# A change to a kernel

A Trainium2 kernel in raw Bass. Each change is traced through the code before it is run; then its result is given, and at the end why.

## The inputs

From the reference program:

~~~python
kernel_name = 'mk_macaron_d1_jaxref_r8_261d13'
~~~

The reference program's inputs, by name, type and shape:

~~~text
L0_attn_resid: float32 [4, 1024, 128]
L0_attn_W_Q: float32 [128, 16, 64]
L0_attn_W_K: float32 [128, 16, 64]
L0_attn_W_V: float32 [128, 16, 64]
L0_attn_W_out: float32 [64, 16, 128]
L0_attn_b_out: float32 [128]
L0_ffn_wqkv: float32 [2, 128, 1536]
L0_ffn_q_scale: float32 [2, 64]
L0_ffn_k_scale: float32 [2, 64]
L0_ffn_wo: float32 [2, 512, 128]
L0_ffn_ln_g: float32 [2, 128]
L0_ffn_ln_b: float32 [2, 128]
L0_ffn_w1: float32 [2, 128, 682]
L0_ffn_b1: float32 [2, 682]
L0_ffn_w2: float32 [2, 341, 128]
L0_ffn_b2: float32 [2, 128]
~~~

## The kernel

This version passes the check below. Parts that the changes do not touch are left out, as marked.

~~~python
from contextlib import ExitStack
import concourse.bass as bass
from concourse import mybir
F32 = mybir.dt.float32
BF16 = mybir.dt.bfloat16
ACT = mybir.ActivationFunctionType
ALU = mybir.AluOpType
AX = mybir.AxisListType
P = 128
BANK = 512
GROUP = BANK // P
LN_EPS = 1e-5
NORM_FLOOR = 1e-24
MASKED = -1e30
def build_program(nc, x_in, wq_t, wk_t, wv, w_out, b_out, wqkv, qk_scale, wo, ln_g, ln_b,
                  w1, b1, w2, b2, rot_cos, rot_sin, local_mask, not_first, causal_mask, identity,
                  out):
    B, TOKENS, DIM = x_in.shape
    T = TOKENS // P
    DEPTH, _, INNER3 = wqkv.shape
    INNER = INNER3 // 3
    DH = qk_scale.shape[3]
    HEADS = INNER // DH
    PAIRS = HEADS // 2
    HID = w2.shape[1]
    HC = (HID + P - 1) // P
    HROWS = [min(P, HID - P * j) for j in range(HC)]
    NT = DEPTH * T
    W = P // 2
    AH = wq_t.shape[1]
    ADH = wq_t.shape[0]
    APAIRS = AH // 2
    CAUSAL_SCALE = float(ADH) ** -0.5
    assert DIM == P and DH == W and ADH == W and B * P == BANK and INNER == BANK
    with ExitStack() as ctx:
        def sb(name, shape, dt=F32, at=ctx):
            return at.enter_context(nc.sbuf_tensor(name, shape, dt))
        def sem(name):
            return ctx.enter_context(nc.semaphore(name))
# ... lines 40 to 90 left out
        wq_sb = sb("wq_sb", [ADH, AH, P], at=causal)
        wk_sb = sb("wk_sb", [ADH, AH, P], at=causal)
        m_sb = sb("m_sb", [P, AH, P], at=causal)
# ... lines 94 to 108 left out
        def bank(name, n=1):
            return ctx.enter_context(nc.psum_tensor(name, [P, n * BANK], F32))
        ps_qk = bank("ps_qk", 2)
        ps_v = bank("ps_v")
        ps_t = bank("ps_t")
        ps_s = bank("ps_s", 2)
# ... lines 115 to 122 left out
        names = """bias_in ln_stats ln_aggr ln_veps ln_rstd ln_out
            a_copied a_turned h_lo h_ready qk_made v_made squared summed clamped normed_r qk_normed
            rot_sin_done rot_cos_done rotated q_turned k_turned q_ready k_kept k_ready v_kept v_ready
            s_made max_ready exp_done rinv_ready p_ready p_turned pt_ready z_made z_ready o_made
            y1_ready t1_made h2_lo h2_ready t2_made c_stats c_agg c_eps c_rstd hn_ready t3_made
            hn_t_ready w1_copied gv_made gelu_done u_done w2_made bias_added y2_done
            m_made m_ready ca_stats ca_aggr ca_veps ca_rstd ca_xn ca_turned ca_xn_t m_copied
            ca_proj ca_q_ready ca_v_ready ca_s ca_max ca_exp ca_pt ca_pt_dve ca_pt_act ca_pv
            ca_rinv_ready ca_r_made ca_rt_ready ca_z_ready ca_o ca_x_added""".split()
        S = {n: sem(n) for n in names}
        def wait(eng, s, n):
            if not isinstance(n, int) or n > 0:
                eng.wait_ge(s, n)
        def stack(eng, body):
            body(0, True, False, False, True)
            body(1, True, True, False, True)
            body(2, True, True, True, True)
            with eng.Fori(3, NT - 1) as i:
                body(i, True, True, True, True)
            body(NT - 1, True, True, True, False)
            body(NT, False, True, True, False)
            body(NT + 1, False, False, True, False)
        def pe_stack(pe, p):
            def turn_tile(i):
                step = NT * p + i
                pe.wait_ge(S["a_copied"], 16 * step + 16)
                wait(pe, S["v_ready"], step * B)
                for b in range(B):
                    mm = pe.transpose(ps_v[:, P * b:P * b + P], a_in[:, b, :], ident[:])
                mm.then_inc(S["a_turned"], 1)
            def body(i, a, b_, c, more):
                step = NT * p + i
                nA, nB, mC = step * B, (step - 1) * B, step - 2
                def scores(k):
                    pe.wait_ge(S["q_ready"], nB + k + 1)
                    pe.wait_ge(S["k_ready"], nB + k + 1)
                    wait(pe, S["exp_done"], nB + k)
                    if k == 0:
                        wait(pe, S["u_done"], (step - 2) * HC)
                    for g in range(HEADS // GROUP):
                        pe.matmul(ps_s[:, BANK * g:BANK * g + BANK], ident_bf[:],
                                  lmask[:, i - 1, :].unsqueeze(1).broadcast_to([P, GROUP, P]),
                                  start=True, stop=False, skip_group_check=True)
                    for h in range(HEADS):
                        keys = k_t[:, k, h // 2, :, :]
                        for w in range(2):
                            mm = pe.matmul(ps_s[W * w:W * w + W, P * h:P * h + P],
                                           q_t[:, k, h, W * w:W * w + W],
                                           keys[:, 0:2, :] if w else keys[:, 0:3:2, :],
                                           start=False, stop=True, skip_group_check=True)
                    mm.then_inc(S["s_made"], 1)
                def project_qk(k):
                    if k == 0:
                        pe.wait_ge(S["h_ready"], step + 1)
                        wait(pe, S["u_done"], (step - 2) * HC)
                    wait(pe, S["qk_normed"], nA + k)
                    for c_ in range(2):
                        mm = pe.matmul(ps_qk[:, INNER * c_:INNER * c_ + INNER], h_t[:, k, 0:P],
                                       wqkv_sb[:, i // T, INNER * c_:INNER * c_ + INNER],
                                       start=True, stop=True)
                    mm.then_inc(S["qk_made"], 1)
                def turn_probs(k):
                    pe.wait_ge(S["p_ready"], nB + k + 1)
                    wait(pe, S["y1_ready"], nB + k)
                    if a and k:
                        wait(pe, S["k_ready"], nA + k)
                    else:
                        wait(pe, S["k_ready"], min(nA, NT * (p + 1) * B) if isinstance(nA, int) else nA)
                    for h in range(HEADS):
                        dst = (ps_w, ps_z)[h // GROUP]
                        mm = pe.transpose(dst[:, P * (h % GROUP):P * (h % GROUP) + P],
                                          probs[:, k % 2, h, :], ident[:])
                    mm.then_inc(S["p_turned"], 1)
                def values(k):
                    pe.wait_ge(S["pt_ready"], nB + k + 1)
                    pe.wait_ge(S["v_ready"], nB + k + 1)
                    for h in range(HEADS):
                        r = W * (h % 2)
                        for w in range(2):
                            v = (v_mix, v_cur)[w]
                            mm = pe.matmul(ps_z[r:r + W, P * (h // 2) + W * w:P * (h // 2) + W * w + W],
                                           v[:, k, DH * h:DH * h + DH], probs_t[:, h, W * w:W * w + W],
                                           start=True, stop=True, skip_group_check=True)
                    mm.then_inc(S["z_made"], 1)
                def project_v(k):
                    wait(pe, S["v_ready"], nA + k)
                    pe.matmul(ps_v[:, :], h_t[:, k, 0:P], wqkv_sb[:, i // T, 2 * INNER:3 * INNER],
                              start=True, stop=True).then_inc(S["v_made"], 1)
# ... lines 211 to 224 left out
                def project_out(k):
                    pe.wait_ge(S["z_ready"], nB + k + 1)
                    for j in range(PAIRS):
                        mm = pe.matmul(ps_w[:, 0:P], z_t[:, j, :], wo_sb[:, (i - 1) // T, j, :],
                                       start=(j == 0), stop=(j == PAIRS - 1))
                    mm.then_inc(S["o_made"], 1)
                def c_turn(src, ready, need, made):
                    pe.wait_ge(S[ready], need)
                    for b in range(B):
                        mm = pe.transpose(ps_t[:, P * b:P * b + P], src[:, b, 0:P], ident[:])
                    mm.then_inc(S[made], 1)
# ... lines 236 to 251 left out
                def narrow():
                    if a:
                        pe.wait_ge(S["q_ready"], nA + B)
                    pe.wait_ge(S["u_done"], (mC + 1) * HC)
                    for b in range(B):
                        for j in range(HC):
                            mm = pe.matmul(ps_t[:, P * b:P * b + P], u_t[0:HROWS[j], j, P * b:P * b + P],
                                           w2_sb[0:HROWS[j], (i - 2) // T, j, :],
                                           start=(j == 0), stop=(j == HC - 1))
                    mm.then_inc(S["w2_made"], 1)
# ... lines 262 to 301 left out
            def shift(src, dst, lo_done, done, count, i):
                wait(act, S[done], count)
                sc.activation(dst[W:P, :, 0], dst[W:P, :, P], ACT.Copy, scale=notfirst[W:P, bass.ds(i, 1)])
                sc.copy(dst[0:W, :, 0:P], src[0:W, :].rearrange("p (b t) -> p b t", b=B))\
                  .then_inc(S[lo_done], 1)
                act.wait_ge(S[lo_done], count + 1)
                sc.copy(dst[W:P, :, 1:P + 1], src[W:P, :].rearrange("p (b t) -> p b t", b=B))\
                  .then_inc(S[done], 1)
            def shift_tile(i):
                act.wait_ge(S["a_turned"], NT * p + i + 1)
                shift(ps_v, h_t, "h_lo", "h_ready", NT * p + i, i)
# ... lines 313 to 315 left out
                def gelu(j):
                    two = (ps_s, ps_qk, ps_s)[j]
                    act.wait_ge(S["gv_made"], mC * HC + j + 1)
                    if j == 0:
                        wait(act, S["w2_made"], mC)
                    sc.activation(u_t[0:HROWS[j], j, :], two[0:HROWS[j], BANK:2 * BANK], ACT.Gelu,
                                  bias=b1_col[0:HROWS[j], bass.ds((i - 2) // T, 1), 1, j])\
                      .then_inc(S["gelu_done"], 1)
# ... lines 324 to 377 left out
                def gate(j):
                    two = (ps_s, ps_qk, ps_s)[j]
                    dve.wait_ge(S["gelu_done"], mC * HC + j + 1)
                    v.scalar_tensor_tensor(u_t[0:HROWS[j], j, :], two[0:HROWS[j], 0:BANK],
                                           b1_col[0:HROWS[j], bass.ds((i - 2) // T, 1), 0, j],
                                           u_t[0:HROWS[j], j, :], ALU.add, ALU.mult)\
                     .then_inc(S["u_done"], 1)
# ... lines 385 to 496 left out
        def pool_enter(pool, p):
            with pool.Fori(0, T) as t:
                n = T * p + t
                pool.wait_ge(S["ln_aggr"], n + 1)
                nc.gpsimd.tensor_tensor(veps[:, 0:B], mv[:, 0:B, 1], eps_t[:, 0:B], ALU.add)\
                  .then_inc(S["ln_veps"], 1)
                pool.wait_ge(S["ln_veps"], n + 1)
                nc.gpsimd.tensor_tensor(rstd[:, 0:B], veps[:, 0:B], minus_half[:, 0:B], ALU.pow)\
                  .then_inc(S["ln_rstd"], 1)
        def pool_stack(pool, p):
            g = nc.gpsimd
            def body(i, a, b_, c, more):
# ... lines 509 to 516 left out
                for k in range(B + 1):
                    if a and k:
                        pool.wait_ge(S["rot_cos_done"], nA + k)
                        g.tensor_tensor(qkr[:, :, :, :], qn[:, :, :, :], qkr[:, :, :, :], ALU.add)\
                         .then_inc(S["rotated"], 1)
                    if c and k == 1:
                        pool.wait_ge(S["c_agg"], mC + 1)
                        g.tensor_tensor(veps[:, 0:B], mv[:, 0:B, 1], eps_t[:, 0:B], ALU.add).then_inc(S["c_eps"], 1)
                        pool.wait_ge(S["c_eps"], mC + 1)
                        g.tensor_tensor(rstd[:, 0:B], veps[:, 0:B], minus_half[:, 0:B], ALU.pow)\
                         .then_inc(S["c_rstd"], 1)
                    if a and k < B:
                        pool.wait_ge(S["clamped"], nA + k + 1)
                        wait(pool, S["qk_normed"], nA + k)
                        g.tensor_tensor(rn[:, :], ss[:, :], minus_half[:, :], ALU.pow)\
                         .then_inc(S["normed_r"], 1)
                    if b_ and k < B:
                        pool.wait_ge(S["rinv_ready"], nB + k + 1)
                        g.tensor_tensor(probs[:, k % 2, :, :], probs[:, k % 2, :, :],
                                        rinv[:, k % 2, :].unsqueeze(2).broadcast_to([P, HEADS, P]),
                                        ALU.mult).then_inc(S["p_ready"], 1)
            stack(pool, body)
        HALF = T // 2
        UNITS = 2 * T
        assert HALF == GROUP and T * P == 2 * BANK
        def groups(i):
            return (i + GROUP) // GROUP
        def groups_before(i, h=0, g=0):
            return sum(2 * groups(m) for m in range(i)) + h * groups(i) + g
        EV = groups_before(T) // 2
        def causal(eng, start, pair_body, flush):
            with eng.Fori(0, B) as b:
                start(b, APAIRS * b)
                pair_body(b, 0, APAIRS * b, 0, True, False)
                with eng.Fori(0, (APAIRS - 2) // 2) as j:
                    pair_body(b, 2 * j + 1, APAIRS * b + 2 * j + 1, 1, True, True)
                    pair_body(b, 2 * j + 2, APAIRS * b + 2 * j + 2, 0, True, True)
                pair_body(b, APAIRS - 1, APAIRS * b + APAIRS - 1, 1, False, True)
                flush(b, APAIRS * b + APAIRS)
        def pe_causal(pe):
            pe.wait_ge(heads_loaded, 16 * 4)
            for h in range(AH):
                dst = (ps_qk, ps_s)[h // (2 * GROUP)]
                c0 = P * (h % (2 * GROUP))
                mm = pe.matmul(dst[:, c0:c0 + P], wq_sb[:, h, :], wk_sb[:, h, :], start=True, stop=True)
            mm.then_inc(S["m_made"], 1)
            def scores(n, par, i, h, tail):
                dst = (ps_qk, ps_s)[h]
                if i == 0:
                    pe.wait_ge(S["ca_q_ready"], 4 * n + 4)
                if i or tail:
                    pe.wait_ge(S["ca_exp"], UNITS * n + 2 * i + h - 1)
                keys = (i + 1) * P
                for c0 in range(0, keys, BANK):
                    c1 = min(keys, c0 + BANK)
                    pe.matmul(dst[:, c0:c1], qm[:, par, h, P * i:P * i + P], xn_t[:, c0:c1],
                              start=True, stop=c1 < keys, skip_group_check=True)
                pe.matmul(dst[:, P * i:P * i + P], ident_bf[:], cmask[:], start=False, stop=True,
                          skip_group_check=True).then_inc(S["ca_s"], 1)
            def turn(n, i, h):
                pe.wait_ge(S["ca_exp"], UNITS * n + 2 * i + h + 1)
                for g in range(groups(i)):
                    k = groups_before(i, h, g)
                    dst, read = ((ps_v, "ca_pt_dve"), (ps_t, "ca_pt_act"))[k % 2]
                    pe.wait_ge(S[read], EV * n + k // 2)
                    for kt in range(GROUP * g, min(i + 1, GROUP * g + GROUP)):
                        mm = pe.transpose(dst[:, P * (kt % GROUP):P * (kt % GROUP) + P],
                                          ca_p[:, i % 2, h, P * kt:P * kt + P], ident[:])
                    mm.then_inc(S["ca_pt"], 1)
            def values(n, par, i):
                k = groups_before(i + 1)
                pe.wait_ge(S["ca_pt_dve"], EV * n + (k + 1) // 2)
                pe.wait_ge(S["ca_pt_act"], EV * n + k // 2)
                if i == 0:
                    pe.wait_ge(S["ca_v_ready"], 2 * n + 2)
                if i % HALF == 0:
                    pe.wait_ge(S["ca_z_ready"], 2 * n + i // HALF)
                for kt in range(i + 1):
                    for h in range(2):
                        mm = pe.matmul(ps_z[W * h:W * h + W, P * (i % HALF):P * (i % HALF) + P],
                                       va[:, par, kt, W * h:W * h + W], ca_pt[:, i % 2, h, kt, :],
                                       start=(kt == 0), stop=(kt == i), skip_group_check=True)
                mm.then_inc(S["ca_pv"], 1)
            def spread_inverses(n, half):
                pe.wait_ge(S["ca_rinv_ready"], 2 * n + half + 1)
                for i in range(HALF * half, HALF * half + HALF):
                    mm = pe.transpose(ps_w[:, P * (i % HALF):P * (i % HALF) + P],
                                      ca_rinv[:, i % HALF, :, :], ident[:])
                mm.then_inc(S["ca_r_made"], 1)
            def project_out(n, pair, half):
                pe.wait_ge(S["ca_z_ready"], 2 * n + half + 1)
                for i in range(HALF):
                    mm = pe.matmul(ps_w[:, P * i:P * i + P], ca_z[:, P * i:P * i + P],
                                   wout_sb[:, pair, :], start=True, stop=True)
                mm.then_inc(S["ca_o"], 1)
            def project(n, pair, par, g):
                if g == 0:
                    pe.wait_ge(S["m_copied"], 16 * n + 16)
                if g < 4:
                    mm = pe.matmul(ps_w[:, :], m_cur[:, par, g // 2, :],
                                   xn_t[:, BANK * (g % 2):BANK * (g % 2) + BANK], start=True, stop=True)
                else:
                    for kt in range(GROUP * (g - 4), GROUP * (g - 3)):
                        mm = pe.matmul(ps_w[:, P * (kt % GROUP):P * (kt % GROUP) + P],
                                       xn_t[:, P * kt:P * kt + P],
                                       wv_sb[:, bass.ds(pair * P, P)], start=True, stop=True)
                mm.then_inc(S["ca_proj"], 1)
            def start(b, n):
                pe.wait_ge(S["m_ready"], 2)
                pe.wait_ge(S["ca_exp"], UNITS * n)
                pe.wait_ge(S["ca_xn"], b + 1)
                for t in range(T):
                    mm = pe.transpose(ps_qk[:, P * t:P * t + P], xn[:, t, :], ident[:])
                mm.then_inc(S["ca_turned"], 1)
                pe.wait_ge(S["ca_xn_t"], b + 1)
                for g in range(6):
                    if g == 0:
                        pe.wait_ge(S["ca_x_added"], 2 * n)
                    elif g < 5:
                        pe.wait_ge(S["ca_q_ready"], 4 * n + g)
                    else:
                        pe.wait_ge(S["ca_v_ready"], 2 * n + 1)
                    project(n, 0, 0, g)
            def pair_body(b, pair, n, par, ahead, tail):
                for i in range(T):
                    if i == 3 and ahead:
                        pe.wait_ge(S["ca_x_added"] if tail else S["ca_v_ready"], 2 * n if tail else 2 * n + 2)
                        project(n + 1, pair + 1, 1 - par, 0)
                    if i == 4 and ahead:
                        pe.wait_ge(S["ca_q_ready"], 4 * n + 5)
                        project(n + 1, pair + 1, 1 - par, 1)
                    for h in range(2):
                        scores(n, par, i, h, tail)
                        if i:
                            turn(n, i - 1, h)
                        elif tail:
                            turn(n - 1, T - 1, h)
                        if i == 7 and h == 0 and ahead:
                            pe.wait_ge(S["ca_q_ready"], 4 * n + 8)
                            project(n + 1, pair + 1, 1 - par, 4)
                    if i == 0 and tail:
                        values(n - 1, 1 - par, T - 2)
                    if i == 1 and tail:
                        values(n - 1, 1 - par, T - 1)
                        pe.wait_ge(S["ca_v_ready"], 2 * n + 2)
                        spread_inverses(n - 1, 1)
                    if i == 2 and tail:
                        project_out(n - 1, pair - 1, 1)
                    if i == 6:
                        project_out(n, pair, 0)
                    if i >= 2:
                        values(n, par, i - 2)
                    if i == 4 and ahead:
                        pe.wait_ge(S["ca_q_ready"], 4 * n + 6)
                        project(n + 1, pair + 1, 1 - par, 2)
                    if i == 5:
                        pe.wait_ge(S["ca_q_ready"] if ahead else S["ca_x_added"], 4 * n + 7 if ahead else 2 * n)
                        spread_inverses(n, 0)
                    if i == 6 and ahead:
                        pe.wait_ge(S["ca_x_added"], 2 * n + 1)
                        project(n + 1, pair + 1, 1 - par, 3)
                    if i == 7 and ahead:
                        pe.wait_ge(S["ca_v_ready"], 2 * n + 3)
                        project(n + 1, pair + 1, 1 - par, 5)
            def flush(b, n):
                for h in range(2):
                    turn(n - 1, T - 1, h)
                values(n - 1, 1, T - 2)
                values(n - 1, 1, T - 1)
                pe.wait_ge(S["ca_x_added"], 2 * n - 1)
                spread_inverses(n - 1, 1)
                project_out(n - 1, APAIRS - 1, 1)
            causal(pe, start, pair_body, flush)
        def act_causal(act):
            sc = nc.scalar
            act.wait_ge(S["m_made"], 1)
            sc.copy(m_sb[:, 0:2 * GROUP, :], ps_qk[:, :]).then_inc(S["m_ready"], 1)
            def evacuate(n, i, h):
                for g in range(groups(i)):
                    k = groups_before(i, h, g)
                    if k % 2:
                        act.wait_ge(S["ca_pt"], 2 * EV * n + k + 1)
                        k1 = min(i + 1, GROUP * g + GROUP)
                        sc.copy(ca_pt[:, i % 2, h, GROUP * g:k1, :], ps_t[:, 0:P * (k1 - GROUP * g)])\
                          .then_inc(S["ca_pt_act"], 1)
            def q_out(n, par, g):
                act.wait_ge(S["ca_proj"], 6 * n + g + 1)
                sc.activation(qm[:, par, g // 2, BANK * (g % 2):BANK * (g % 2) + BANK], ps_w[:, :],
                              ACT.Copy, scale=CAUSAL_SCALE).then_inc(S["ca_q_ready"], 1)
            def spread_out(n, half):
                act.wait_ge(S["ca_r_made"], 2 * n + half + 1)
                sc.copy(ca_rt[:, :], ps_w[:, :]).then_inc(S["ca_rt_ready"], 1)
            def start(b, n):
                act.wait_ge(S["ca_turned"], b + 1)
                sc.copy(xn_t[:, :], ps_qk[:, :]).then_inc(S["ca_xn_t"], 1)
                for g in range(4):
                    q_out(n, 0, g)
            def pair_body(b, pair, n, par, ahead, tail):
                for i in range(T):
                    for h in range(2):
                        act.wait_ge(S["ca_max"], UNITS * n + 2 * i + h + 1)
                        sc.activation(ca_p[:, i % 2, h, 0:(i + 1) * P], (ps_qk, ps_s)[h][:, 0:(i + 1) * P],
                                      ACT.Exp, bias=ca_nmax[:, par, i, h:h + 1],
                                      accum_out=ca_rsum[:, par, i, h:h + 1]).then_inc(S["ca_exp"], 1)
                        if i == 3 and h == 0 and ahead:
                            q_out(n + 1, 1 - par, 0)
                        if i == 4 and h == 0 and ahead:
                            q_out(n + 1, 1 - par, 1)
                        if i:
                            evacuate(n, i - 1, h)
                        elif tail:
                            evacuate(n - 1, T - 1, h)
                    if i == 1 and tail:
                        spread_out(n - 1, 1)
                    if i == 4 and ahead:
                        q_out(n + 1, 1 - par, 2)
                    if i == 5:
                        spread_out(n, 0)
                    if i == 6 and ahead:
                        q_out(n + 1, 1 - par, 3)
            def flush(b, n):
                for h in range(2):
                    evacuate(n - 1, T - 1, h)
                spread_out(n - 1, 1)
            causal(act, start, pair_body, flush)
        def dve_causal(dve):
            v = nc.vector
            dve.wait_ge(S["m_made"], 1)
            v.tensor_copy(m_sb[:, 2 * GROUP:AH, :], ps_s[:, :]).then_inc(S["m_ready"], 1)
            def evacuate(n, i, h):
                for g in range(groups(i)):
                    k = groups_before(i, h, g)
                    if k % 2 == 0:
                        dve.wait_ge(S["ca_pt"], 2 * EV * n + k + 1)
                        k1 = min(i + 1, GROUP * g + GROUP)
                        v.tensor_copy(ca_pt[:, i % 2, h, GROUP * g:k1, :], ps_v[:, 0:P * (k1 - GROUP * g)])\
                         .then_inc(S["ca_pt_dve"], 1)
            def v_out(n, par, g):
                dve.wait_ge(S["ca_proj"], 6 * n + g + 1)
                v.tensor_copy(va[:, par, GROUP * (g - 4):GROUP * (g - 3), :], ps_w[:, :])\
                 .then_inc(S["ca_v_ready"], 1)
            def invert(n, par, half):
                dve.wait_ge(S["ca_exp"], UNITS * n + UNITS // 2 * (half + 1))
                wait(dve, S["ca_r_made"], 2 * n + half)
                sums = ca_rsum[:, par, HALF * half:HALF * half + HALF, :]
                v.reciprocal(ca_rinv[:, :, :, :], sums.unsqueeze(3).broadcast_to([P, HALF, 2, W]))\
                 .then_inc(S["ca_rinv_ready"], 1)
            def z_out(n, half):
                dve.wait_ge(S["ca_rt_ready"], 2 * n + half + 1)
                dve.wait_ge(S["ca_pv"], T * n + HALF * (half + 1))
                v.tensor_tensor(ca_z[:, :], ps_z[:, :], ca_rt[:, :], ALU.mult).then_inc(S["ca_z_ready"], 1)
            def x_add(b, n, half):
                dve.wait_ge(S["ca_o"], 2 * n + half + 1)
                dve.wait_ge(S["ca_x_added"], 2 * n + half)
                tiles = x[:, bass.ds(b, 1), HALF * half:HALF * half + HALF, :]
                v.tensor_tensor(tiles, tiles, ps_w[:, :], ALU.add).then_inc(S["ca_x_added"], 1)
            def start(b, n):
                for t in range(T):
                    st = v.bn_stats(stats[:, t, :], x[:, bass.ds(b, 1), t, :])
                st.then_inc(S["ca_stats"], 1)
                dve.wait_ge(S["ca_stats"], b + 1)
                v.memset(spare[:, :], 0.0)
                for t in range(T):
                    st = v.bn_aggr(mv[:, t, :], stats[:, t, :])
                st.then_inc(S["ca_aggr"], 1)
                dve.wait_ge(S["ca_rstd"], b + 1)
                dve.wait_ge(S["ca_turned"], b)
                for t in range(T):
                    st = v.tensor_scalar(xn[:, t, :], x[:, bass.ds(b, 1), t, :], mv[:, t, 0:1],
                                         rstd[:, t:t + 1], ALU.subtract, ALU.mult)
                st.then_inc(S["ca_xn"], 1)
                for g in (4, 5):
                    v_out(n, 0, g)
            def pair_body(b, pair, n, par, ahead, tail):
                for i in range(T):
                    for h in range(2):
                        dve.wait_ge(S["ca_s"], UNITS * n + 2 * i + h + 1)
                        v.tensor_reduce(ca_nmax[:, par, i, h:h + 1], (ps_qk, ps_s)[h][:, 0:(i + 1) * P],
                                        AX.X, ALU.max, negate=True).then_inc(S["ca_max"], 1)
                        if i:
                            evacuate(n, i - 1, h)
                        elif tail:
                            evacuate(n - 1, T - 1, h)
                        if i == 7 and h == 0 and ahead:
                            v_out(n + 1, 1 - par, 4)
                    if i == 0 and tail:
                        invert(n - 1, 1 - par, 1)
                    if i == 1 and tail:
                        z_out(n - 1, 1)
                    if i == 2 and tail:
                        x_add(b, n - 1, 1)
                    if i == 4:
                        invert(n, par, 0)
                    if i == 5:
                        z_out(n, 0)
                    if i == 6:
                        x_add(b, n, 0)
                    if i == 7 and ahead:
                        v_out(n + 1, 1 - par, 5)
            def flush(b, n):
                for h in range(2):
                    evacuate(n - 1, T - 1, h)
                invert(n - 1, 1, 1)
                z_out(n - 1, 1)
                x_add(b, n - 1, 1)
            causal(dve, start, pair_body, flush)
        def pool_causal(pool):
            g = nc.gpsimd
            def start(b, n):
                pool.wait_ge(S["ca_aggr"], b + 1)
                g.tensor_tensor(veps[:, :], mv[:, :, 1], eps_t[:, :], ALU.add).then_inc(S["ca_veps"], 1)
                pool.wait_ge(S["ca_veps"], b + 1)
                g.tensor_tensor(rstd[:, :], veps[:, :], minus_half[:, 0:T], ALU.pow).then_inc(S["ca_rstd"], 1)
            with pool.Fori(0, B) as b:
                start(b, APAIRS * b)
        def sp_stack(sp, p):
            def body(i, a, b_, c, more):
                step = NT * p + i
                mC = step - 2
                if a:
                    if isinstance(i, int) and i == 0:
                        sp.wait_ge(S["ln_out"], T * (p + 1))
                    wait(sp, S["a_turned"], step)
                    sp.dma_start(a_in[:, :, :], y[:, :, i, :]).then_inc(S["a_copied"], 16)
                if c:
                    lay = (i - 2) // T
                    lay = lay if isinstance(lay, int) else sp.snap(lay)
                    wait(sp, S["gv_made"], mC * HC)
                    sp.dma_start(w1_cur[:, :], w1[bass.ds(lay, 1), :, :].rearrange("l k n -> k (l n)"))\
                      .then_inc(S["w1_copied"], 16)
            stack(sp, body)
        def sp_causal(sp):
            def start(b, n):
                sp.wait_ge(S["m_ready"], 2)
                sp.wait_ge(S["ca_proj"], 6 * n)
                sp.dma_start(m_cur[:, 0, :, :], m_sb[:, 0:2, :]).then_inc(S["m_copied"], 16)
            def pair_body(b, pair, n, par, ahead, tail):
                if ahead:
                    sp.wait_ge(S["ca_proj"], 6 * n + 1)
                    sp.dma_start(m_cur[:, 1 - par, :, :], m_sb[:, bass.ds(2 * pair + 2, 2), :])\
                      .then_inc(S["m_copied"], 16)
            causal(sp, start, pair_body, lambda b, n: None)
        block = ctx.enter_context(nc.Block())
        @block.sync
        def _(sp):
            sp.dma_start(x[:, :, :, :], x_in.rearrange("b (t p) d -> p b t d", p=P)).then_inc(x_loaded, 16)
            for dst, src in ((ident[:, :], identity), (wqkv_sb[:, :, :], wqkv.rearrange("l k n -> k l n")),
                             (wo_sb[:, :, :, :], wo.rearrange("l (j k) n -> k l j n", k=P)),
                             (g_col[:, :], ln_g), (b_col[:, :], ln_b), (b1_col[:, :, :, :], b1),
                             (b2_row[:, :, :], b2), (bout_row[:, :], b_out), (scale_row[:, :, :, :], qk_scale),
                             (notfirst[:, :], not_first), (probs[:, 0, 0:2, :], local_mask),
                             (probs[:, 1, 0, :], causal_mask)):
                sp.dma_start(dst, src).then_inc(const_loaded, 16)
            for j in range(HC):
                sp.dma_start(w2_sb[0:HROWS[j], :, j, :],
                             w2[:, P * j:P * j + HROWS[j], :].rearrange("l k n -> k l n")).then_inc(const_loaded, 16)
            for lay in range(DEPTH):
                for table, base in ((cos_t, rot_cos), (sin_t, rot_sin)):
                    sp.dma_start(table[:, lay * T:lay * T + T, :, :],
                                 base.rearrange("(t p) c d -> p t c d", p=P)).then_inc(const_loaded, 16)
            sp_stack(sp, 0)
            sp.wait_ge(stack_done, 1)
            for dst, src in ((wq_sb[:, :, :], wq_t), (wk_sb[:, :, :], wk_t), (wv_sb[:, :], wv),
                             (wout_sb[:, :, :], w_out)):
                sp.dma_start(dst, src).then_inc(heads_loaded, 16)
            sp_causal(sp)
            sp_stack(sp, 1)
            sp.wait_ge(stack_done, 2)
            sp.dma_start(out.rearrange("b (t p) d -> p b t d", p=P), x[:, :, :, :]).then_inc(stored, 16)
            sp.wait_ge(stored, 16)
        CONSTS = 16 * (12 + HC + 2 * DEPTH)
        @block.tensor
        def _(pe):
            pe.wait_ge(tables_ready, 1)
            pe_stack(pe, 0)
            pe_causal(pe)
            pe_stack(pe, 1)
        @block.scalar
        def _(act):
            act.wait_ge(tables_ready, 1)
            act.wait_ge(q_zeroed, 2)
            act_stack(act, 0)
            act_causal(act)
            act.wait_ge(q_zeroed, 4)
            act_stack(act, 1)
        @block.vector
        def _(dve):
            v = nc.vector
            dve.wait_ge(const_loaded, CONSTS)
            v.tensor_copy(ident_bf[:, :], ident[:, :])
            v.tensor_copy(cmask[:, :], probs[:, 1, 0, :])
            masks = lmask[:, :, :].rearrange("p (l t) k -> p l t k", l=DEPTH)
            for lay in range(DEPTH):
                v.tensor_copy(masks[:, lay, 0, :], probs[:, 0, 0, :])
                v.tensor_copy(masks[:, lay, 1:T, :],
                              probs[:, 0, 1, :].unsqueeze(1).broadcast_to([P, T - 1, P]))
                half = DH // 2
                tiles = slice(lay * T, lay * T + T)
                v.tensor_tensor(cos_t[:, tiles, :, :], cos_t[:, tiles, :, :],
                                scale_row[:, lay, :, :].unsqueeze(1).broadcast_to([P, T, 2, DH]), ALU.mult)
                for lo, hi in ((0, half), (half, 0)):
                    last = v.tensor_tensor(sin_t[:, tiles, :, lo:lo + half], sin_t[:, tiles, :, lo:lo + half],
                                           scale_row[:, lay, :, hi:hi + half].unsqueeze(1)
                                           .broadcast_to([P, T, 2, half]), ALU.mult)
            last.then_inc(tables_ready, 1)
            dve.wait_ge(tables_ready, 1)
            dve.wait_ge(x_loaded, 16)
            for p in range(2):
                dve_enter(dve, p)
                dve_stack(dve, p)
                dve.wait_ge(S["y2_done"], NT * (p + 1))
                v.scalar_tensor_tensor(x[:, :, :, :], y[:, :, NT:NT + T, :], 0.5, x[:, :, :, :],
                                       ALU.mult, ALU.add).then_inc(stack_done, 1)
                dve.wait_ge(stack_done, p + 1)
                if p == 0:
                    dve_causal(dve)
                    dve.wait_ge(S["ca_x_added"], 2 * APAIRS * B)
        @block.gpsimd
        def _(pool):
            g = nc.gpsimd
            g.memset(minus_half[:, :], -0.5)
            g.memset(eps_t[:, :], LN_EPS).then_inc(powers_ready, 1)
            pool.wait_ge(powers_ready, 1)
            pool.wait_ge(tables_ready, 1)
            for p in range(2):
                if p == 1:
                    pool.wait_ge(S["ca_x_added"], 2 * APAIRS * B)
                g.memset(q_t[0:W, :, 1:HEADS:2, :], 0.0).then_inc(q_zeroed, 1)
                pool.wait_ge(q_zeroed, 2 * p + 1)
                g.memset(q_t[W:P, :, 0:HEADS:2, :], 0.0).then_inc(q_zeroed, 1)
                pool.wait_ge(q_zeroed, 2 * p + 2)
                pool_enter(pool, p)
                pool_stack(pool, p)
                if p == 0:
                    pool.wait_ge(stack_done, 1)
                    pool_causal(pool)
def kernel(L0_attn_resid, L0_attn_W_Q, L0_attn_W_K, L0_attn_W_V, L0_attn_W_out, L0_attn_b_out,
# ... lines 954 to 977 left out
    own, before = np.where(j <= i, 0.0, MASKED), np.where(j >= i, 0.0, MASKED)
    nothing = np.full((w, w), MASKED)
# ... lines 980 to 1009 left out
    args = [nc.dram_tensor(f"in_{k}", a.shape, mb.dt.from_np(a.dtype), kind="ExternalInput").ap()
            for k, a in arrays.items()]
    result = nc.dram_tensor("result", (batches, tokens, dim), mb.dt.float32, kind="ExternalOutput").ap()
# ... lines 1013 to 1016 left out
~~~

## The check

Each version is built for the chip and then run in the instruction-level simulator with its race detector on. The run must end, and the outputs must be finite and agree with the reference within bounds. A version can fail by a data race, a semaphore race, a deadlock, NaN or inf, wrong values, a read of memory that it has not written, or a refusal by the build. The simulator fills memory that was never written with NaN and refuses most reads of bytes that still belong to an earlier tile.

## Change 1, to the kernel above

~~~diff
--- before.py
+++ after.py
@@ -126,7 +126,7 @@
             s_made max_ready exp_done rinv_ready p_ready p_turned pt_ready z_made z_ready o_made
             y1_ready t1_made h2_lo h2_ready t2_made c_stats c_agg c_eps c_rstd hn_ready t3_made
             hn_t_ready w1_copied gv_made gelu_done u_done w2_made bias_added y2_done
-            m_made m_ready ca_stats ca_aggr ca_veps ca_rstd ca_xn ca_turned ca_xn_t m_copied
+            m_made ca_stats ca_aggr ca_veps ca_rstd ca_xn ca_turned ca_xn_t m_copied
             ca_proj ca_q_ready ca_v_ready ca_s ca_max ca_exp ca_pt ca_pt_dve ca_pt_act ca_pv
             ca_rinv_ready ca_r_made ca_rt_ready ca_z_ready ca_o ca_x_added""".split()
         S = {n: sem(n) for n in names}
@@ -558,14 +558,14 @@
             for h in range(AH):
                 dst = (ps_qk, ps_s)[h // (2 * GROUP)]
                 c0 = P * (h % (2 * GROUP))
-                mm = pe.matmul(dst[:, c0:c0 + P], wq_sb[:, h, :], wk_sb[:, h, :], start=True, stop=True)
-            mm.then_inc(S["m_made"], 1)
+                pe.matmul(dst[:, c0:c0 + P], wq_sb[:, h, :], wk_sb[:, h, :], start=True, stop=True)\
+                  .then_inc(S[{0: "ca_r_made", 1: "ca_turned", 2: "ca_proj"}.get(h, "m_made")], 1)
             def scores(n, par, i, h, tail):
                 dst = (ps_qk, ps_s)[h]
                 if i == 0:
                     pe.wait_ge(S["ca_q_ready"], 4 * n + 4)
                 if i or tail:
-                    pe.wait_ge(S["ca_exp"], UNITS * n + 2 * i + h - 1)
+                    pe.wait_ge(S["ca_exp"], 1 + UNITS * n + 2 * i + h - 1)
                 keys = (i + 1) * P
                 for c0 in range(0, keys, BANK):
                     c1 = min(keys, c0 + BANK)
@@ -574,23 +574,23 @@
                 pe.matmul(dst[:, P * i:P * i + P], ident_bf[:], cmask[:], start=False, stop=True,
                           skip_group_check=True).then_inc(S["ca_s"], 1)
             def turn(n, i, h):
-                pe.wait_ge(S["ca_exp"], UNITS * n + 2 * i + h + 1)
+                pe.wait_ge(S["ca_exp"], 1 + UNITS * n + 2 * i + h + 1)
                 for g in range(groups(i)):
                     k = groups_before(i, h, g)
                     dst, read = ((ps_v, "ca_pt_dve"), (ps_t, "ca_pt_act"))[k % 2]
-                    pe.wait_ge(S[read], EV * n + k // 2)
+                    pe.wait_ge(S[read], 1 + EV * n + k // 2)
                     for kt in range(GROUP * g, min(i + 1, GROUP * g + GROUP)):
                         mm = pe.transpose(dst[:, P * (kt % GROUP):P * (kt % GROUP) + P],
                                           ca_p[:, i % 2, h, P * kt:P * kt + P], ident[:])
                     mm.then_inc(S["ca_pt"], 1)
             def values(n, par, i):
                 k = groups_before(i + 1)
-                pe.wait_ge(S["ca_pt_dve"], EV * n + (k + 1) // 2)
-                pe.wait_ge(S["ca_pt_act"], EV * n + k // 2)
+                pe.wait_ge(S["ca_pt_dve"], 1 + EV * n + (k + 1) // 2)
+                pe.wait_ge(S["ca_pt_act"], 1 + EV * n + k // 2)
                 if i == 0:
                     pe.wait_ge(S["ca_v_ready"], 2 * n + 2)
                 if i % HALF == 0:
-                    pe.wait_ge(S["ca_z_ready"], 2 * n + i // HALF)
+                    pe.wait_ge(S["ca_z_ready"], 1 + 2 * n + i // HALF)
                 for kt in range(i + 1):
                     for h in range(2):
                         mm = pe.matmul(ps_z[W * h:W * h + W, P * (i % HALF):P * (i % HALF) + P],
@@ -604,7 +604,7 @@
                                       ca_rinv[:, i % HALF, :, :], ident[:])
                 mm.then_inc(S["ca_r_made"], 1)
             def project_out(n, pair, half):
-                pe.wait_ge(S["ca_z_ready"], 2 * n + half + 1)
+                pe.wait_ge(S["ca_z_ready"], 1 + 2 * n + half + 1)
                 for i in range(HALF):
                     mm = pe.matmul(ps_w[:, P * i:P * i + P], ca_z[:, P * i:P * i + P],
                                    wout_sb[:, pair, :], start=True, stop=True)
@@ -622,8 +622,7 @@
                                        wv_sb[:, bass.ds(pair * P, P)], start=True, stop=True)
                 mm.then_inc(S["ca_proj"], 1)
             def start(b, n):
-                pe.wait_ge(S["m_ready"], 2)
-                pe.wait_ge(S["ca_exp"], UNITS * n)
+                pe.wait_ge(S["ca_exp"], 1 + UNITS * n)
                 pe.wait_ge(S["ca_xn"], b + 1)
                 for t in range(T):
                     mm = pe.transpose(ps_qk[:, P * t:P * t + P], xn[:, t, :], ident[:])
@@ -631,7 +630,7 @@
                 pe.wait_ge(S["ca_xn_t"], b + 1)
                 for g in range(6):
                     if g == 0:
-                        pe.wait_ge(S["ca_x_added"], 2 * n)
+                        pe.wait_ge(S["ca_x_added"], 1 + 2 * n)
                     elif g < 5:
                         pe.wait_ge(S["ca_q_ready"], 4 * n + g)
                     else:
@@ -640,7 +639,7 @@
             def pair_body(b, pair, n, par, ahead, tail):
                 for i in range(T):
                     if i == 3 and ahead:
-                        pe.wait_ge(S["ca_x_added"] if tail else S["ca_v_ready"], 2 * n if tail else 2 * n + 2)
+                        pe.wait_ge(S["ca_x_added"] if tail else S["ca_v_ready"], 2 * n + 1 if tail else 2 * n + 2)
                         project(n + 1, pair + 1, 1 - par, 0)
                     if i == 4 and ahead:
                         pe.wait_ge(S["ca_q_ready"], 4 * n + 5)
@@ -670,10 +669,10 @@
                         pe.wait_ge(S["ca_q_ready"], 4 * n + 6)
                         project(n + 1, pair + 1, 1 - par, 2)
                     if i == 5:
-                        pe.wait_ge(S["ca_q_ready"] if ahead else S["ca_x_added"], 4 * n + 7 if ahead else 2 * n)
+                        pe.wait_ge(S["ca_q_ready"] if ahead else S["ca_x_added"], 4 * n + 7 if ahead else 2 * n + 1)
                         spread_inverses(n, 0)
                     if i == 6 and ahead:
-                        pe.wait_ge(S["ca_x_added"], 2 * n + 1)
+                        pe.wait_ge(S["ca_x_added"], 1 + 2 * n + 1)
                         project(n + 1, pair + 1, 1 - par, 3)
                     if i == 7 and ahead:
                         pe.wait_ge(S["ca_v_ready"], 2 * n + 3)
@@ -683,14 +682,15 @@
                     turn(n - 1, T - 1, h)
                 values(n - 1, 1, T - 2)
                 values(n - 1, 1, T - 1)
-                pe.wait_ge(S["ca_x_added"], 2 * n - 1)
+                pe.wait_ge(S["ca_x_added"], 1 + 2 * n - 1)
                 spread_inverses(n - 1, 1)
                 project_out(n - 1, APAIRS - 1, 1)
             causal(pe, start, pair_body, flush)
         def act_causal(act):
             sc = nc.scalar
-            act.wait_ge(S["m_made"], 1)
-            sc.copy(m_sb[:, 0:2 * GROUP, :], ps_qk[:, :]).then_inc(S["m_ready"], 1)
+            act.wait_ge(S["m_made"], AH - 3)
+            for h, done in ((0, "ca_exp"), (GROUP, "ca_pt_act")):
+                sc.copy(m_sb[:, h:h + GROUP, :], ps_qk[:, P * h:P * h + BANK]).then_inc(S[done], 1)
             def evacuate(n, i, h):
                 for g in range(groups(i)):
                     k = groups_before(i, h, g)
@@ -700,14 +700,14 @@
                         sc.copy(ca_pt[:, i % 2, h, GROUP * g:k1, :], ps_t[:, 0:P * (k1 - GROUP * g)])\
                           .then_inc(S["ca_pt_act"], 1)
             def q_out(n, par, g):
-                act.wait_ge(S["ca_proj"], 6 * n + g + 1)
+                act.wait_ge(S["ca_proj"], 1 + 6 * n + g + 1)
                 sc.activation(qm[:, par, g // 2, BANK * (g % 2):BANK * (g % 2) + BANK], ps_w[:, :],
                               ACT.Copy, scale=CAUSAL_SCALE).then_inc(S["ca_q_ready"], 1)
             def spread_out(n, half):
-                act.wait_ge(S["ca_r_made"], 2 * n + half + 1)
+                act.wait_ge(S["ca_r_made"], 1 + 2 * n + half + 1)
                 sc.copy(ca_rt[:, :], ps_w[:, :]).then_inc(S["ca_rt_ready"], 1)
             def start(b, n):
-                act.wait_ge(S["ca_turned"], b + 1)
+                act.wait_ge(S["ca_turned"], 1 + b + 1)
                 sc.copy(xn_t[:, :], ps_qk[:, :]).then_inc(S["ca_xn_t"], 1)
                 for g in range(4):
                     q_out(n, 0, g)
@@ -741,8 +741,11 @@
             causal(act, start, pair_body, flush)
         def dve_causal(dve):
             v = nc.vector
-            dve.wait_ge(S["m_made"], 1)
-            v.tensor_copy(m_sb[:, 2 * GROUP:AH, :], ps_s[:, :]).then_inc(S["m_ready"], 1)
+            dve.wait_ge(S["m_made"], AH - 3)
+            for h, done in ((0, "ca_x_added"), (3, "ca_pt_dve"), (6, "ca_z_ready")):
+                h1 = min(h + 3, 2 * GROUP)
+                v.tensor_copy(m_sb[:, 2 * GROUP + h:2 * GROUP + h1, :], ps_s[:, P * h:P * h1])\
+                 .then_inc(S[done], 1)
             def evacuate(n, i, h):
                 for g in range(groups(i)):
                     k = groups_before(i, h, g)
@@ -752,12 +755,12 @@
                         v.tensor_copy(ca_pt[:, i % 2, h, GROUP * g:k1, :], ps_v[:, 0:P * (k1 - GROUP * g)])\
                          .then_inc(S["ca_pt_dve"], 1)
             def v_out(n, par, g):
-                dve.wait_ge(S["ca_proj"], 6 * n + g + 1)
+                dve.wait_ge(S["ca_proj"], 1 + 6 * n + g + 1)
                 v.tensor_copy(va[:, par, GROUP * (g - 4):GROUP * (g - 3), :], ps_w[:, :])\
                  .then_inc(S["ca_v_ready"], 1)
             def invert(n, par, half):
-                dve.wait_ge(S["ca_exp"], UNITS * n + UNITS // 2 * (half + 1))
-                wait(dve, S["ca_r_made"], 2 * n + half)
+                dve.wait_ge(S["ca_exp"], 1 + UNITS * n + UNITS // 2 * (half + 1))
+                wait(dve, S["ca_r_made"], 1 + 2 * n + half)
                 sums = ca_rsum[:, par, HALF * half:HALF * half + HALF, :]
                 v.reciprocal(ca_rinv[:, :, :, :], sums.unsqueeze(3).broadcast_to([P, HALF, 2, W]))\
                  .then_inc(S["ca_rinv_ready"], 1)
@@ -767,7 +770,7 @@
                 v.tensor_tensor(ca_z[:, :], ps_z[:, :], ca_rt[:, :], ALU.mult).then_inc(S["ca_z_ready"], 1)
             def x_add(b, n, half):
                 dve.wait_ge(S["ca_o"], 2 * n + half + 1)
-                dve.wait_ge(S["ca_x_added"], 2 * n + half)
+                dve.wait_ge(S["ca_x_added"], 1 + 2 * n + half)
                 tiles = x[:, bass.ds(b, 1), HALF * half:HALF * half + HALF, :]
                 v.tensor_tensor(tiles, tiles, ps_w[:, :], ALU.add).then_inc(S["ca_x_added"], 1)
             def start(b, n):
@@ -780,7 +783,7 @@
                     st = v.bn_aggr(mv[:, t, :], stats[:, t, :])
                 st.then_inc(S["ca_aggr"], 1)
                 dve.wait_ge(S["ca_rstd"], b + 1)
-                dve.wait_ge(S["ca_turned"], b)
+                dve.wait_ge(S["ca_turned"], 1 + b)
                 for t in range(T):
                     st = v.tensor_scalar(xn[:, t, :], x[:, bass.ds(b, 1), t, :], mv[:, t, 0:1],
                                          rstd[:, t:t + 1], ALU.subtract, ALU.mult)
@@ -847,12 +850,13 @@
             stack(sp, body)
         def sp_causal(sp):
             def start(b, n):
-                sp.wait_ge(S["m_ready"], 2)
-                sp.wait_ge(S["ca_proj"], 6 * n)
+                sp.wait_ge(S["ca_pt_act"], 1 + EV * n)
+                sp.wait_ge(S["ca_z_ready"], 1 + 2 * n)
+                sp.wait_ge(S["ca_proj"], 1 + 6 * n)
                 sp.dma_start(m_cur[:, 0, :, :], m_sb[:, 0:2, :]).then_inc(S["m_copied"], 16)
             def pair_body(b, pair, n, par, ahead, tail):
                 if ahead:
-                    sp.wait_ge(S["ca_proj"], 6 * n + 1)
+                    sp.wait_ge(S["ca_proj"], 1 + 6 * n + 1)
                     sp.dma_start(m_cur[:, 1 - par, :, :], m_sb[:, bass.ds(2 * pair + 2, 2), :])\
                       .then_inc(S["m_copied"], 16)
             causal(sp, start, pair_body, lambda b, n: None)
@@ -930,7 +934,7 @@
                 dve.wait_ge(stack_done, p + 1)
                 if p == 0:
                     dve_causal(dve)
-                    dve.wait_ge(S["ca_x_added"], 2 * APAIRS * B)
+                    dve.wait_ge(S["ca_x_added"], 1 + 2 * APAIRS * B)
         @block.gpsimd
         def _(pool):
             g = nc.gpsimd
@@ -940,7 +944,7 @@
             pool.wait_ge(tables_ready, 1)
             for p in range(2):
                 if p == 1:
-                    pool.wait_ge(S["ca_x_added"], 2 * APAIRS * B)
+                    pool.wait_ge(S["ca_x_added"], 1 + 2 * APAIRS * B)
                 g.memset(q_t[0:W, :, 1:HEADS:2, :], 0.0).then_inc(q_zeroed, 1)
                 pool.wait_ge(q_zeroed, 2 * p + 1)
                 g.memset(q_t[W:P, :, 0:HEADS:2, :], 0.0).then_inc(q_zeroed, 1)
~~~

### Trace

1. The hunks in order.
 - The name list drops `m_ready`.
 - PE: the 16 matmuls of `wq_sb`/`wk_sb` into `ps_qk`/`ps_s` each increment: h=0 `ca_r_made`, h=1 `ca_turned`, h=2 `ca_proj`, the rest `m_made`.
 - PE `scores`, `turn`, `values`, `project_out`: waits on `ca_exp`, `ca_pt_*`, `ca_z_ready` gain 1.
 - PE `start`: the wait `m_ready >= 2` goes, and `ca_exp` and `ca_x_added` gain 1.
 - PE `pair_body` and `flush`: `ca_x_added` waits gain 1.
 - ACT: the `ps_qk` copy splits in two, incrementing `ca_exp` and `ca_pt_act`; waits on `ca_proj`, `ca_r_made`, `ca_turned` gain 1.
 - DVE: the `ps_s` copy splits in three, incrementing `ca_x_added`, `ca_pt_dve`, `ca_z_ready`; waits gain 1.
 - SP: `m_ready` is replaced by `ca_pt_act` and `ca_z_ready`; `ca_proj` gains 1.
 - DVE and Pool final waits on `ca_x_added` gain 1.

2. Shapes. `ps_qk` and `ps_s` have two banks of 512 floats, GROUP is 4, and the old copy put two banks into `m_sb[:, 2*GROUP:AH]`, so AH is 16 and APAIRS is 8. ACT copies h=0: `m_sb[:, 0:4]` from columns 0 to 512, then h=4: `m_sb[:, 4:8]` from 512 to 1024. DVE copies with h=0,3,6 give h1=3,6,8: `m_sb` rows 8:11, 11:14, 14:16 from columns 0:384, 384:768, 768:1024. Everything is covered once. The middle one crosses a bank boundary, as the old two-bank copy did. Operands stay fp32 PSUM into SBUF on engines that read PSUM.

3. Is `m_made >= AH - 3` reachable and sufficient? Heads 3 to 15 give 13 increments, the last from h=15. The Trainium skill states that matmuls complete in program order, so 13 covers h=0 to 2 as well. This holds.

4. Are the offsets even? Each borrowed semaphore gets one early increment, so each wait should rise by one.
 - `ca_r_made`: `spread_out` 1+2n+half+1, `invert` 1+2n+half. First trip 2 and 1. Good.
 - `ca_turned`: ACT b+2, DVE b+1. At b=0 DVE needs 1, which h=1 supplies. Good.
 - `ca_proj`: `q_out`, `v_out`, both SP waits. Good.
 - `ca_exp`: `scores`, `turn`, `start`, `invert`. At n=0, i=1, h=0 `scores` needs 2: the copy plus exp(0,0). Same meaning as before.
 - `ca_pt_dve`/`ca_pt_act`: `turn`, `values` and, for `ca_pt_act`, SP. EV = (4·2+4·4)/2 = 12; per pair each increments 12 times. Good.
 - `ca_z_ready`: `values`, `project_out`, SP. Good.
 - `ca_x_added`: `start`, i=3, i=5, i=6, `flush`, `x_add`, the two ends. At i=5 without ahead, 2n+1 means 2n real additions. The last count is 1+2·8·B. Good.
 Each semaphore is incremented by a single engine, in its own order, so no wait is met by different engines' increments. Whether an unprinted part of a stack uses these names cannot be read.

5. Can the new SP waits block for ever? At b=0 they need 1, 1 and 1, all from the prologue. At b=1, n=8: `ca_pt_act` 97 = 1+12·8 and `ca_z_ready` 17 = 1+2·8, both reached by the flush of b=0. That flush uses `turn`, `values`, `spread_inverses` and `project_out`, none of which needs the next `m_copied`. No cycle here.

6. Does SP read finished `m_sb`? It waits for the second ACT copy and the third DVE copy, both last in their strict-FIFO queues. `m_cur` slices for later pairs come after these waits on the same queue. Closed by `sp.wait_ge(S["ca_pt_act"], 1 + EV * n)` and `sp.wait_ge(S["ca_z_ready"], 1 + 2 * n)`.

7. The removed wait in PE `start`. Formerly `pe.wait_ge(S["m_ready"], 2)` meant that ACT had read all of `ps_qk` and DVE all of `ps_s`. Then come `pe.transpose(ps_qk[:, P * t:P * t + P], xn[:, t, :], ident[:])` for t=0 to 7. t=0 to 3 write bank 0 and t=4 to 7 write bank 1. Which line now waits for ACT's copy of bank 1?
 - `ca_exp >= 1` at n=0 is met by the h=0 copy, which read columns 0:512, bank 0 only. The h=4 copy reads columns 512:1024 and increments `ca_pt_act`; it starts after the first on ACT, so the first's increment says nothing of it.
 - `ca_xn >= 1` comes from DVE. Before it DVE waits on `m_made`, `ca_stats`, `ca_rstd` (Pool, itself waiting on `ca_aggr` from DVE) and `ca_turned >= 1` (PE's h=1). None of them passes through ACT.
 - SP waits on `ca_pt_act` and its DMA raises `m_copied`, but PE waits on `m_copied` only in `project` with g=0, after the eight transposes.
 - ACT's own next wait, `ca_turned >= 2`, follows those transposes and holds nothing back.
 So ACT's read of `ps_qk` bank 1 and PE's write of it are unordered at b=0. The Trainium skill adds that a TensorE write and a ScalarE read of one bank and quadrant at once raise a collision.

8. Could elapsed time hide it? DVE has three copies, eight `bn_stats`, eight `bn_aggr`, the Pool power and eight `tensor_scalar` before `ca_xn`, while ACT has one 512-column copy left. In practice the copy very likely ends first, so values would probably be right. That is timing, not a semaphore path, and the race detector asks for an order.

9. And `ps_s`? Its first new write is `scores` with h=1, after `ca_q_ready` and hence `m_copied`, which follows SP's wait on `ca_z_ready`, the last DVE copy. `ca_xn` comes later still on DVE than the copies. Ordered. For b>0, `ca_exp >= 1 + UNITS * n` counts later ACT work, after the h=4 copy in the queue, so the gap is only at b=0.

10. Weighing. The counts, copies and waits balance. The one fault is the write of `ps_qk` bank 1 at the first `start`, which nothing orders after ACT's second copy. It exists on every schedule as a missing order, although real overlap is unlikely. A report of a data race is forecast; otherwise the version would pass.

Verdict before the run: it fails with a data race (chance of passing: 10 in 100).

### Result

The version failed with a data race.

~~~text
PsumBankConflict: PSUM bank conflict (core 0): PE WRITE(ps_qk) and the earlier Activation READ(ps_qk) both use PSUM bank 1, partitions 0-31, and nothing orders them: the earlier instruction is Activation instruction #1122 and engine PE is only synchronized with Activation instructions through #1121.
Prior Instruction I-6146 : ACT TensorCopy out=[dt.float32@m_sb_set+512:[[2048, 128], [1, 512]]] in=[dt.float32@ps_qk_set+512:[[1024, 128], [1, 512]]]  update:S[ca_pt_act]++1
Current Instruction I-2076 :  PE Matmult out=[dt.float32@ps_qk_set+512:[[1024, 128], [1, 128]]] in=[dt.float32@ident_set:[[128, 128], [1, 128]], dt.float32@xn_set+512:[[1024, 128], [1, 128]]] start_tensor_calc=True stop_tensor_calc=True is_transpose=True tile_size=(128, 128) tile_position=(0, 0) 
~~~

## Trying a fix

Step 7 found this fault. The read is ACT's copy of `ps_qk` from offset 512, with `update:S[ca_pt_act]++1`, Activation #1122; PE is synchronized only through #1121, consistent with the `ca_exp` copy. The write at `xn_set+512` is the transpose of t=4 in PE `start`.

~~~diff
--- before.py
+++ after.py
@@ -624,4 +624,5 @@
             def start(b, n):
                 pe.wait_ge(S["ca_exp"], 1 + UNITS * n)
+                pe.wait_ge(S["ca_pt_act"], 1 + EV * n)
                 pe.wait_ge(S["ca_xn"], b + 1)
                 for t in range(T):
~~~

At b=0 the new wait needs 1, which only the second ACT copy supplies, so both banks are read before the transposes. At b=1 it needs 97, the total after the flush of b=0, whose turns PE has already issued, so it cannot block. Later `ca_pt_act` increments need turns after this wait, so they race with nothing. `ps_s` is ordered through `m_copied`. The remaining risk is a second missing order that the first report hid. Chance of passing: 91 in 100.

The patched version passed the check.

The pass confirms that `pe.wait_ge(S["ca_pt_act"], 1 + EV * n)` closes the gap, and the simulator reported no second fault; the patched version was not run on a chip. It is a cure and keeps `m_ready` out. It gives up overlap of the first `start`'s transposes with ACT's second copy. For later batches PE has already waited for that count in the flush. Moving the `m_copied` wait ahead of the transposes would also order them.

## Why change 1 failed

An increment vouches for its own copy and, because ScalarE's queue is strict FIFO, for earlier ACT copies, never for a later one. Before the change a single ACT copy read both banks, and PE's wait for `m_ready` at 2 covered it.

The Trainium skill says a TensorE write meeting a ScalarE read in one bank and quadrant raises PSUM_COLLISION, and that the colliding reader mostly gets wrong data, so on a chip `m_sb` could be wrong if the two overlapped. Whether they do there is timing, not run.

The trace in hindsight. Step 7 decided it. Recounting gives 16 heads, 13 increments of `m_made`, EV 12, and 97 and 17 for the second batch, as the trace had. Steps 3, 5, 7 and 9 hold. Step 4 left open the unprinted stack parts, and step 8's view that the copy very likely ends first is a timing guess, not run. The pass of the patched version shows the remaining offsets and the split DVE copies clean in the simulator.

To carry over. When one completion semaphore is replaced by borrowed ones and its copy is split, check for every buffer or bank reused next that the consumer is ordered, directly or through other waits, after the last part of the copy that reads it. An earlier part's increment does not give that order.
